# First-trip schedule of the macaron FFN phase: LayerNorm of the next block, expert and projection weight splits, tanh/SiLU order and third-expert matmul order on VectorE, ScalarE and TensorE

A Trainium2 kernel in raw Bass, reviewed for correctness before it was run.

## The reference

~~~python
import numpy as np
import jax
import jax.numpy as jnp
def _softmax(x, axis=-1):
    return jax.nn.softmax(x, axis=axis)
def _gelu(x):
    return jax.nn.gelu(x, approximate=True)
def _silu(x):
    return jax.nn.silu(x)
def _sigmoid(x):
    return jax.nn.sigmoid(x)
def _layernorm(x, axis=-1, eps=1e-05):
    m = jnp.mean(x, axis=axis, keepdims=True)
    v = jnp.var(x, axis=axis, keepdims=True)
    return (x - m) / jnp.sqrt(v + eps)
def _scatter_add(tgt, idx, src, axis=0):
    return tgt.at[idx].add(src)
def _segment_sum(src, seg, n):
    return jax.ops.segment_sum(src, seg, n)
kernel_name = 'mk_macaron_d1_jaxref_r8_adf06d'
def setup_inputs(seed: int=0):
    np.random.seed(seed)
    _w = jnp.asarray
    def _L0_attn_setup():
        import jax, jax.numpy as jnp
        import numpy as np
        HIDDEN = 256
        NUM_HEADS = 16
        NUM_KV_HEADS = 4
        HEAD_DIM = 128
        ROPE_BASE = 10000.0
        def apply_rope(x):
            B, H, S, D = x.shape
            half = D // 2
            inv_freq = 1.0 / ROPE_BASE ** (jnp.arange(half, dtype=jnp.float32) / half)
            ang = jnp.arange(S, dtype=jnp.float32)[:, None] * inv_freq[None, :]
            cos = jnp.cos(ang).astype(x.dtype)
            sin = jnp.sin(ang).astype(x.dtype)
            x1, x2 = (x[..., :half], x[..., half:])
            return jnp.concatenate([x1 * cos - x2 * sin, x1 * sin + x2 * cos], axis=-1)
        key = jax.random.key(seed)
        ks = jax.random.split(key, 6)
        B, S = (2, 256)
        sd = 1.0 / np.sqrt(HIDDEN)
        x = jax.random.normal(ks[0], (B, S, HIDDEN), dtype=jnp.float32)
        wq = jax.random.normal(ks[1], (NUM_HEADS * HEAD_DIM, HIDDEN), dtype=jnp.float32) * sd
        wk = jax.random.normal(ks[2], (NUM_KV_HEADS * HEAD_DIM, HIDDEN), dtype=jnp.float32) * sd
        wv = jax.random.normal(ks[3], (NUM_KV_HEADS * HEAD_DIM, HIDDEN), dtype=jnp.float32) * sd
        wo = jax.random.normal(ks[4], (HIDDEN, NUM_HEADS * HEAD_DIM), dtype=jnp.float32) * sd
        key_weights = jnp.ones((NUM_HEADS,), dtype=jnp.float32)
        return {'x': x, 'wq': wq, 'wk': wk, 'wv': wv, 'wo': wo, 'key_weights': key_weights}
    _L0_attn_in = _L0_attn_setup()
    def _L0_ffn_setup():
        import jax, jax.numpy as jnp
        import numpy as np
        TOP_K = 2
        EPS = 1e-06
        key = jax.random.key(seed)
        ks = jax.random.split(key, 5)
        B, S, D, E = (4, 256, 256, 8)
        sd = 1.0 / np.sqrt(D)
        return {'x': jax.random.normal(ks[0], (B, S, D), jnp.float32), 'router_w': jax.random.normal(ks[1], (D, E), jnp.float32) * sd, 'router_b': jnp.zeros((E,), jnp.float32), 'expert_w': jax.random.normal(ks[2], (E, D, D), jnp.float32) * sd, 'expert_b': jnp.zeros((E, D), jnp.float32), 'proj_w': jax.random.normal(ks[3], (D, D), jnp.float32) * sd, 'proj_b': jnp.zeros((D,), jnp.float32), 'norm_w': jnp.ones((D,), jnp.float32)}
    _L0_ffn_in = _L0_ffn_setup()
    _d = {'L0_attn_x': _L0_attn_in['x'], 'L0_attn_wq': _L0_attn_in['wq'], 'L0_attn_wk': _L0_attn_in['wk'], 'L0_attn_wv': _L0_attn_in['wv'], 'L0_attn_wo': _L0_attn_in['wo'], 'L0_attn_key_weights': _L0_attn_in['key_weights'], 'L0_ffn_router_w': _L0_ffn_in['router_w'], 'L0_ffn_router_b': _L0_ffn_in['router_b'], 'L0_ffn_expert_w': _L0_ffn_in['expert_w'], 'L0_ffn_expert_b': _L0_ffn_in['expert_b'], 'L0_ffn_proj_w': _L0_ffn_in['proj_w'], 'L0_ffn_proj_b': _L0_ffn_in['proj_b'], 'L0_ffn_norm_w': _L0_ffn_in['norm_w']}
    _x0 = _d['L0_attn_x']
    _d['L0_attn_x'] = jax.random.normal(jax.random.fold_in(jax.random.key(seed), 1), (4, 512, 256), dtype=_x0.dtype)
    del _x0
    return _d
def reference(L0_attn_x, L0_attn_wq, L0_attn_wk, L0_attn_wv, L0_attn_wo, L0_attn_key_weights, L0_ffn_router_w, L0_ffn_router_b, L0_ffn_expert_w, L0_ffn_expert_b, L0_ffn_proj_w, L0_ffn_proj_b, L0_ffn_norm_w):
    def _L0_attn_ref(x, wq, wk, wv, wo, key_weights):
        import jax, jax.numpy as jnp
        import numpy as np
        HIDDEN = 256
        NUM_HEADS = 16
        NUM_KV_HEADS = 4
        HEAD_DIM = 128
        ROPE_BASE = 10000.0
        def apply_rope(x):
            B, H, S, D = x.shape
            half = D // 2
            inv_freq = 1.0 / ROPE_BASE ** (jnp.arange(half, dtype=jnp.float32) / half)
            ang = jnp.arange(S, dtype=jnp.float32)[:, None] * inv_freq[None, :]
            cos = jnp.cos(ang).astype(x.dtype)
            sin = jnp.sin(ang).astype(x.dtype)
            x1, x2 = (x[..., :half], x[..., half:])
            return jnp.concatenate([x1 * cos - x2 * sin, x1 * sin + x2 * cos], axis=-1)
        B, S, _ = x.shape
        g = NUM_HEADS // NUM_KV_HEADS
        scale = HEAD_DIM ** (-0.5)
        q = (x @ wq.T).reshape(B, S, NUM_HEADS, HEAD_DIM).transpose(0, 2, 1, 3)
        k = (x @ wk.T).reshape(B, S, NUM_KV_HEADS, HEAD_DIM).transpose(0, 2, 1, 3)
        v = (x @ wv.T).reshape(B, S, NUM_KV_HEADS, HEAD_DIM).transpose(0, 2, 1, 3)
        q = apply_rope(q)
        k = apply_rope(k)
        k = jnp.repeat(k, g, axis=1)
        v = jnp.repeat(v, g, axis=1)
        k = k * key_weights[None, :, None, None]
        scores = jnp.einsum('bhqd,bhkd->bhqk', q, k) * scale
        causal = jnp.triu(jnp.ones((S, S), dtype=bool), k=1)
        scores = jnp.where(causal, -jnp.inf, scores)
        attn = jax.nn.softmax(scores, axis=-1)
        out = jnp.einsum('bhqk,bhkd->bhqd', attn, v)
        out = out.transpose(0, 2, 1, 3).reshape(B, S, NUM_HEADS * HEAD_DIM)
        return out @ wo.T
    def _L0_ffn_ref(x, router_w, router_b, expert_w, expert_b, proj_w, proj_b, norm_w):
        import jax, jax.numpy as jnp
        import numpy as np
        TOP_K = 2
        EPS = 1e-06
        B, S, D = x.shape
        E = router_b.shape[0]
        logits = jnp.einsum('bsd,de->bse', x, router_w) + router_b
        topk_vals, topk_idx = jax.lax.top_k(logits, TOP_K)
        topk_w = jax.nn.softmax(topk_vals, axis=-1)
        full_w = jnp.sum(jax.nn.one_hot(topk_idx, E, dtype=x.dtype) * topk_w[..., None], axis=-2)
        xf = x.reshape(-1, D)
        h = jnp.einsum('td,edf->etf', xf, expert_w) + expert_b[:, None, :]
        expert_out = jax.nn.silu(h)
        combined = jnp.einsum('etf,te->tf', expert_out, full_w.reshape(-1, E)).reshape(B, S, D)
        out = jnp.einsum('bsd,df->bsf', combined, proj_w) + proj_b
        y = x + out
        rms = jnp.sqrt(jnp.mean(y * y, axis=-1, keepdims=True) + EPS)
        return norm_w * (y / rms)
    x = L0_attn_x
    x = x + 0.5 * _L0_ffn_ref(_layernorm(x, axis=-1), L0_ffn_router_w, L0_ffn_router_b, L0_ffn_expert_w, L0_ffn_expert_b, L0_ffn_proj_w, L0_ffn_proj_b, L0_ffn_norm_w)
    x = x + _L0_attn_ref(_layernorm(x, axis=-1), L0_attn_wq, L0_attn_wk, L0_attn_wv, L0_attn_wo, L0_attn_key_weights)
    x = x + 0.5 * _L0_ffn_ref(_layernorm(x, axis=-1), L0_ffn_router_w, L0_ffn_router_b, L0_ffn_expert_w, L0_ffn_expert_b, L0_ffn_proj_w, L0_ffn_proj_b, L0_ffn_norm_w)
    return x
_drawn_inputs = setup_inputs
def setup_inputs(seed=0):
    import zlib
    import numpy as np
    out = dict(_drawn_inputs(seed))
    spreads = {'L0_attn_key_weights': (1.0, 0.2),
     'L0_ffn_router_b': (0.0, 0.1),
     'L0_ffn_expert_b': (0.0, 0.271),
     'L0_ffn_proj_b': (0.0, 0.1),
     'L0_ffn_norm_w': (1.0, 0.2)}
    factors = {}
    for name, (base, spread) in spreads.items():
        noise = np.random.default_rng([zlib.crc32(name.encode()), seed]).standard_normal(out[name].shape)
        drawn = base * np.exp(spread * noise) if base else spread * noise
        out[name] = jnp.asarray(drawn.astype(out[name].dtype))
    for name, factor in factors.items():
        out[name] = (out[name] * factor).astype(out[name].dtype)
    return out
~~~

## The kernel before

This version passed the check below.

Parts that the change does not touch are left out, as marked.

~~~python
from contextlib import ExitStack
import numpy as np
import concourse.bass as bass
from concourse import mybir
F32 = mybir.dt.float32
F32R = mybir.dt.float32r
U32 = mybir.dt.uint32
ALU = mybir.AluOpType
ACT = mybir.ActivationFunctionType
P = 128
D = 256
C = D // P
BATCH, SEQ = 4, 512
TOKENS = BATCH * SEQ
TILES = TOKENS // P
BT = SEQ // P
HEADS, KV, HD = 16, 4, 128
G = HEADS // KV
NR = G + 1
E = 8
LN_EPS = 1e-5
RMS_EPS = 1e-6
QKV = (G + 2) * HD
GW = C * QKV + G * D
COLS = C * E + C * D + E * C
ROWS = 2 * D + 2 * E + HEADS
BIG = 1e30
ROPE_BASE = 10000.0
# ... lines 29 to 34 left out
def ffn_phase(nc, tag, d, shared, step_sems, passed, first, split, out):
    x, ident, z, zh, zl, e_raw, wa_hi, wa_lo, cosT, sinT, ga, gb, gc, vT = shared
    raw_done, vt_done, wb_in, swap_in = step_sems
    with ExitStack() as ctx:
        def sb(name, shape, dt=F32):
            return ctx.enter_context(nc.sbuf_tensor(f"{tag}_{name}", shape, dt))
        def ps(name, shape):
            return ctx.enter_context(nc.psum_tensor(f"{tag}_{name}", shape, F32))
        def sem(name):
            return ctx.enter_context(nc.semaphore(f"{tag}_{name}"))
        e_hi, e_lo = sb("e_hi", [P, E, C * D], F32R), sb("e_lo", [P, E, C * D], F32R)
        cols = sb("cols", [P, COLS])
        r_raw = cols[:, 0:C * E].rearrange("p (c e) -> p c e", c=C)
        p_raw = cols[:, C * E:C * E + C * D].rearrange("p (c d) -> p c d", c=C)
        e_bias = cols[:, C * E + C * D:COLS]
        p_hi, p_lo = sb("p_hi", [P, C, D], F32R), sb("p_lo", [P, C, D], F32R)
        r_hl = sb("r_hl", [P, C, P], F32R)
        r_h0 = sb("r_h0", [P, C, P], F32R)
# ... lines 53 to 83 left out
        rows_in, cols_in, pick_in, pick_done = (sem(n) for n in ("rows_in", "cols_in", "pick_in", "pick_done"))
        e_hi_done, e_lo_done, p_split, r_split, setup, consts = (sem(n) for n in ("e_hi_done", "e_lo_done", "p_split", "r_split", "setup", "consts"))
        ln_stats, ln_aggr, ln_var, rstd_done, z_done = (sem(n) for n in ("ln_stats", "ln_aggr", "ln_var", "rstd_done", "z_done"))
        half_set = sem("half_set")
# ... lines 88 to 100 left out
        RING = len(ex_ps)
# ... lines 102 to 104 left out
        SUMS = (1, 2, 3, 5, 7)
        ACC = C * len(SUMS)
        PAIRS = C * 2
        GATE = 20
        LAST = BATCH - 1
        J0 = 0 if first else 1
        def block_of(j):
            return j - BATCH if isinstance(j, int) and j >= BATCH else j
        block = ctx.enter_context(nc.Block())
        @block.sync
# ... lines 115 to 170 left out
        def _(pool):
# ... lines 172 to 179 left out
            def residual(j):
                if first or not (isinstance(j, int) and j == 0):
                    pool.wait_ge(z_done, BT * (j - J0) + BT)
                pool.tensor_tensor(zres[:, bass.ds((j % 2) * BT, BT), :], z[:],
# ... lines 184 to 194 left out
            def add_rows(i):
                pool.wait_ge(xn_done, BT * i + BT)
                xb = x[:, bass.ds(i * BT, BT), :]
                pool.tensor_tensor(xb, xb, y[:], ALU.add).then_inc(x_done, 1)
            def body(i, prev, more):
                if more or first:
                    rstd(i + 1)
                if prev:
                    inverse_rms(i - 1)
                if first and not more:
                    scale_queries(i)
                for j, e in enumerate(SUMS if more else SUMS[:-1]):
                    for f in range(C):
                        n = C * e + f
                        if e < 4:
                            pool.wait_ge(mult_done, MULT0 + C * E * i + n + 1)
                        else:
                            pool.wait_ge(pair_done, PAIRS * i + C * (e // 2 - 2) + f + 1)
                        if j > 0:
                            pool.wait_ge(acc_done, ACC * i + C * (j - 1) + f + 1)
                        pool.tensor_tensor(acc[:, f, :], acc[:, f, :], u_ring[n % 4][:], ALU.add).then_inc(acc_done, 1)
                    if e == 3:
                        if first and more:
                            scale_queries(i)
                        if more:
                            residual(i + 1)
                        if prev:
                            add_rows(i - 1)
            if first:
# ... lines 224 to 236 left out
        def _(dve):
            dve.sem_inc(mult_done, MULT0)
            def norm_stats(j):
                b, k = block_of(j), (j - J0) * BT
                if isinstance(j, int) and j >= BATCH:
# ... lines 242 to 248 left out
                dve.tensor_scalar(ve[:], mv[:, :, 1], LN_EPS, None, ALU.add).then_inc(ln_var, 1)
            def norm_rows(j):
                b = block_of(j)
                dve.wait_ge(rstd_done, j - J0 + 1)
                if isinstance(j, int) and j > BATCH:
                    dve.wait_ge(tz_done, C * j)
                elif not isinstance(j, int) or j > 0:
                    dve.wait_ge(zres_done, j)
                for t in range(BT):
                    dve.tensor_scalar(z[:, t, :], x[:, bass.ds(b * BT + t, 1), :], mv[:, t, 0:1], rs[:, t:t + 1],
                                      ALU.subtract, ALU.mult).then_inc(z_done, 1)
            def z_rest(j):
                for c in range(C):
                    dve.wait_ge(zhi_done, C * (j - J0) + c + 1)
                    to = bass.ds(block_of(j) * SEQ, SEQ)
                    dve.tensor_tensor(zl[:, c, to], t_ps[c][:], zh[:, c, to].bitcast(F32), ALU.subtract).then_inc(zlo_done, 1)
            def gating(j):
                g = GATE * j
# ... lines 267 to 275 left out
                dve.wait_ge(gate, g + 6)
                dve.tensor_tensor(gap[:].unsqueeze(2), top[:, :, 0:1], top[:, :, 1:2], ALU.subtract).then_inc(gap_done, 1)
                for t in range(BT):
                    dve.max_index(topi[:, t, :], top[:, t, :], lg[:, t, :]).then_inc(gate, 1)
# ... lines 280 to 285 left out
                dve.wait_ge(tanh_done, j + 1)
                dve.tensor_scalar(w0[:], th[:], 0.5, 0.5, ALU.mult, ALU.add).then_inc(gate, 1)
                dve.tensor_scalar(w1[:], th[:], -0.5, 0.5, ALU.mult, ALU.add).then_inc(gate, 1)
                dve.wait_ge(gate, g + 15)
                dve.tensor_tensor(oh0[:], oh0[:], w0[:].unsqueeze(2).to_broadcast([P, BT, E]), ALU.mult).then_inc(gate, 1)
                dve.tensor_tensor(oh1[:], oh1[:], w1[:].unsqueeze(2).to_broadcast([P, BT, E]), ALU.mult).then_inc(gate, 1)
                dve.wait_ge(gate, g + 17)
                dve.tensor_tensor(full[:], oh0[:], oh1[:], ALU.add).then_inc(gate, 1)
                dve.wait_ge(gate, g + 18)
                dve.tensor_copy(full_hi[:], full[:]).then_inc(gate, 1)
                dve.wait_ge(gate, g + 19)
                dve.tensor_copy(fw[:, :, 0:E], full_hi[:].bitcast(F32)).then_inc(gate, 1)
                dve.tensor_tensor(fw[:, :, E:2 * E], full[:], full_hi[:].bitcast(F32), ALU.subtract).then_inc(fw_done, 1)
            def expert_rest(e):
                dve.wait_ge(e_hi_done, e + 1)
                dve.tensor_tensor(e_lo[:, e, :], e_raw[:, e, :], e_hi[:, e, :].bitcast(F32), ALU.subtract).then_inc(e_lo_done, 1)
            def sum_rest(i):
                for f in range(C):
                    dve.wait_ge(chi_done, C * i + f + 1)
                    dve.tensor_tensor(cl[:, f, :], acc[:, f, :], ch[:, f, :].bitcast(F32), ALU.subtract).then_inc(clo_done, 1)
            def add_residual(i, u):
                if u == 0:
                    dve.wait_ge(x_done, X0 + i)
                    dve.wait_ge(zres_done, i + 1)
                dve.wait_ge(y_done, 2 * i + u + 1)
                dve.tensor_tensor(y[:, 2 * u:2 * u + 2, :], w_ps[u][:].rearrange("p (t d) -> p t d", t=2),
                                  zres[:, bass.ds((i % 2) * BT + 2 * u, 2), :], ALU.add).then_inc(yadd_done, 1)
            def mean_square(i):
                dve.wait_ge(sq_done, BT * i + BT)
                dve.tensor_scalar(ms[:], ss[:], 1.0 / D, RMS_EPS, ALU.mult, ALU.add).then_inc(rms, 1)
            def scale_rows(i):
                dve.wait_ge(rr_done, i + 1)
                for t in range(BT):
                    dve.scalar_tensor_tensor(out=y[:, t, :], in0=y[:, t, :], scalar=rr[:, t:t + 1], in1=n_w,
                                             op0=ALU.mult, op1=ALU.mult).then_inc(xn_done, 1)
            def group_rest(i, half):
                part = slice(half * GW // 2, (half + 1) * GW // 2)
                dve.wait_ge(a_hi_done, 2 * i + half + 1)
                dve.tensor_tensor(a_lo[:, part], a_raw[:, part], a_hi[:, part].bitcast(F32), ALU.subtract).then_inc(a_lo_done, 1)
            def body(i, prev, more):
                gating(i)
                if prev:
                    sum_rest(i - 1)
                else:
                    for e in range(E // 2, E):
                        expert_rest(e)
                    dve.wait_ge(e_hi_done, E + 1)
                    dve.tensor_tensor(p_lo[:], p_raw, p_hi[:].bitcast(F32), ALU.subtract).then_inc(p_split, 1)
                if more or first:
                    norm_stats(i + 1)
                if prev:
                    add_residual(i - 1, 0)
                    add_residual(i - 1, 1)
                group_at = (E - 2, E - 1) if more else (2, 3)
                for e in range(E):
                    for f in range(C):
                        n = C * e + f
                        dve.wait_ge(silu_done, SILU0 + C * E * i + n + 1)
                        if f == 0:
                            dve.wait_ge(sel_done, E * i + e + 1)
                        if e in (3, 4, 5, 7):
                            dve.wait_ge(acc_done, ACC * i + C * (3 if e == 7 else e - 3) + f + 1)
                        if e == 6:
                            dve.wait_ge(pair_done, PAIRS * i + f + 1)
                        to = acc[:, f, :] if e == 0 else u_ring[n % 4][:]
                        dve.tensor_tensor(to, s_ring[n % 4][:], w_ps[e % 2][:], ALU.mult).then_inc(mult_done, 1)
                    if e == 0 and prev:
                        mean_square(i - 1)
                    if e == 0 and (more or first):
                        norm_rows(i + 1)
                    if e == 2 and prev:
                        scale_rows(i - 1)
                    if e == 4 and (more or first):
                        z_rest(i + 1)
                    if e in (5, 7):
                        dve.wait_ge(mult_done, MULT0 + C * E * i + C * e + C)
                        for f in range(C):
                            even, odd = u_ring[(C * (e - 1) + f) % 4], u_ring[(C * e + f) % 4]
                            dve.tensor_tensor(odd[:], odd[:], even[:], ALU.add).then_inc(pair_done, 1)
                    if first and e in group_at:
                        group_rest(i, group_at.index(e))
                if not more:
                    dve.wait_ge(pair_done, PAIRS * i + PAIRS)
                    dve.wait_ge(acc_done, ACC * i + ACC - C)
                    for f in range(C):
                        dve.tensor_tensor(acc[:, f, :], acc[:, f, :], u_ring[(C * (E - 1) + f) % 4][:], ALU.add).then_inc(acc_done, 1)
            if not first:
                expert_rest(0)
            dve.memset(fw[:], 0.0).then_inc(setup, 1)
            dve.memset(r_hl[:].bitcast(F32), 0.0).then_inc(setup, 1)
            dve.memset(r_h0[:].bitcast(F32), 0.0).then_inc(setup, 1)
            if first:
                dve.wait_ge(x_in[0], 16)
                norm_stats(0)
            dve.wait_ge(cols_in, 16)
            dve.wait_ge(setup, 3)
            dve.tensor_copy(r_hl[:, :, 0:E], r_raw).then_inc(r_split, 1)
            dve.tensor_copy(r_h0[:, :, 0:E], r_raw).then_inc(r_split, 1)
            dve.wait_ge(r_split, 2)
            dve.tensor_tensor(r_hl[:, :, E:2 * E], r_raw, r_hl[:, :, 0:E].bitcast(F32), ALU.subtract).then_inc(r_split, 1)
            if first:
                norm_rows(0)
                z_rest(0)
            for e in range(0 if first else 1, E // 2):
                expert_rest(e)
            dve.wait_ge(pick_in, 16)
            dve.tensor_copy(pick[:], pick_raw).then_inc(pick_done, 1)
            dve.wait_ge(rows_in, 16)
            dve.tensor_scalar(n_w, n_w, 0.5, None, ALU.mult).then_inc(consts, 1)
            if first:
                dve.tensor_scalar(kw, kw, -float(HD) ** -0.5, None, ALU.mult).then_inc(consts, 1)
# ... lines 397 to 405 left out
            if first:
                norm_stats(BATCH + 1)
            add_residual(LAST, 0)
            if first:
                norm_rows(BATCH + 1)
            add_residual(LAST, 1)
            for u in range(2):
                half = slice(2 * u, 2 * u + 2)
                dve.wait_ge(sq_done, BT * LAST + 2 * u + 2)
                dve.tensor_scalar(ms[:, half], ss[:, half], 1.0 / D, RMS_EPS, ALU.mult, ALU.add).then_inc(rms, 1)
            if first:
                z_rest(BATCH + 1)
            for u in range(2):
                dve.wait_ge(rr_done, LAST + u + 1)
                for t in (2 * u, 2 * u + 1):
                    dve.scalar_tensor_tensor(out=y[:, t, :], in0=y[:, t, :], scalar=rr[:, t:t + 1], in1=n_w,
                                             op0=ALU.mult, op1=ALU.mult).then_inc(xn_done, 1)
                dve.wait_ge(xn_done, BT * LAST + 2 * u + 2)
                xb = x[:, LAST * BT + 2 * u:LAST * BT + 2 * u + 2, :]
                dve.tensor_tensor(xb, xb, y[:, 2 * u:2 * u + 2, :], ALU.add).then_inc(x_done, 1)
        @block.scalar
        def _(act):
            act.sem_inc(silu_done, SILU0)
            def z_lead(j):
                for c in range(C):
                    act.wait_ge(tz_done, C * (j - J0) + c + 1)
                    act.activation(zh[:, c, bass.ds(block_of(j) * SEQ, SEQ)], t_ps[c][:], ACT.Copy).then_inc(zhi_done, 1)
            def logits_out(j):
                act.wait_ge(rout_done, j + 1)
                act.activation(rT[:], t_ps[0][0:2 * E, :], ACT.Copy).then_inc(rT_done, 1)
            def half_tanh(j):
                act.wait_ge(gap_done, j + 1)
                act.activation(th[:], gap[:], ACT.Tanh, scale=0.5).then_inc(tanh_done, 1)
            def weights_out(j):
                act.wait_ge(tw_done, j + 1)
                act.activation(wT[:], t_ps[0][0:2 * E, :], ACT.Copy).then_inc(wT_done, 1)
            def expert_lead(e):
                if first:
                    act.wait_ge(e_in[e], 16)
                act.activation(e_hi[:, e, :], e_raw[:, e, :], ACT.Copy).then_inc(e_hi_done, 1)
            def silu(i, e):
                for f in range(C):
                    n = C * e + f
                    act.wait_ge(ex_done, C * E * i + n + 1)
                    act.wait_ge(mult_done, C * E * i + n + 1)
                    act.activation(s_ring[n % 4][:], ex_ps[n % RING][:], ACT.Silu,
                                   bias=e_bias[:, n:n + 1]).then_inc(silu_done, 1)
            def sum_lead(i):
                for f in range(C):
                    act.wait_ge(acc_done, ACC * i + ACC - C + f + 1)
                    act.activation(ch[:, f, :], acc[:, f, :], ACT.Copy).then_inc(chi_done, 1)
            def squares(i):
                for t in range(BT):
                    act.wait_ge(yadd_done, 2 * i + t // 2 + 1)
                    act.activation(sq[:, t, :], y[:, t, :], ACT.Square, accum_out=ss[:, t:t + 1]).then_inc(sq_done, 1)
            def group_lead(i, half):
                if half == 0:
                    act.wait_ge(a_scaled, C * i + C)
                    if not (isinstance(i, int) and i == 0):
                        act.wait_ge(a_out, 32 * i)
                part = slice(half * GW // 2, (half + 1) * GW // 2)
                act.activation(a_hi[:, part], a_raw[:, part], ACT.Copy).then_inc(a_hi_done, 1)
            def step_out(k):
                act.wait_ge(ex_done, C * E * BATCH + k + 1)
                if k < NR:
                    if k == 0:
                        act.wait_ge(a_lo_done, C * KV)
                    act.activation(raw[k], ex_ps[k % RING][:], ACT.Copy).then_inc(raw_done, 1)
                else:
                    act.activation(vT[:], ex_ps[k % RING][:], ACT.Copy).then_inc(vt_done, 1)
            def body(i, prev, more):
                if first or prev:
                    logits_out(i)
                silu(i, 0)
                if not (first or prev):
                    logits_out(i)
                silu(i, 1)
                half_tanh(i)
                if prev:
                    sum_lead(i - 1)
                else:
                    for e in range(E // 2, E):
                        expert_lead(e)
                    act.activation(p_hi[:], p_raw, ACT.Copy).then_inc(e_hi_done, 1)
                weights_out(i)
                if prev:
                    squares(i - 1)
                group_at = (E - 3, E - 2) if more else (2, 3)
                for e in range(2, E):
                    silu(i, e)
                    if e == 4 and (more or first):
                        z_lead(i + 1)
                    if first and e in group_at:
                        group_lead(i, group_at.index(e))
            if not first:
                expert_lead(0)
            act.wait_ge(half_set, 2)
            act.activation(warm[:, 2], warm[:, 0], ACT.Silu).then_inc(half_set, 1)
            if first:
                z_lead(0)
            for e in range(0 if first else 1, E // 2):
                expert_lead(e)
            act.wait_ge(cols_in, 16)
            body(0, False, True)
            with act.Fori(1, LAST) as i:
                body(i, True, True)
            body(LAST, True, False)
            if first:
                step_out(0)
                step_out(1)
            sum_lead(LAST)
            squares(LAST)
            if first:
                z_lead(BATCH + 1)
                for k in range(2, NR + 1):
                    step_out(k)
        @block.tensor
        def _(pe):
            def transpose_z(j):
                pe.wait_ge(z_done, BT * (j - J0) + BT)
                if isinstance(j, int) and j > BATCH:
                    pe.wait_ge(zlo_done, C * j)
                for c in range(C):
                    for t in range(BT):
                        r = pe.transpose(t_ps[c][:, t * P:(t + 1) * P], z[:, t, c * P:(c + 1) * P], ident[:])
                    r.then_inc(tz_done, 1)
            def router(j):
                if first or not (isinstance(j, int) and j == 0):
                    pe.wait_ge(zlo_done, C * (j - J0) + C)
                b = bass.ds(j * SEQ, SEQ)
# ... lines 536 to 544 left out
            def weights_T(j):
# ... lines 546 to 548 left out
                r.then_inc(tw_done, 1)
            def expert(i, e):
                if isinstance(i, int) and i == 0:
                    pe.wait_ge(e_lo_done, e + 1)
                for f in range(C):
# ... lines 554 to 562 left out
                    r.then_inc(ex_done, 1)
            def select(i, e, prev):
                if e == 0:
                    pe.wait_ge(wT_done, i + 1)
                if e < 2 and prev:
                    pe.wait_ge(yadd_done, 2 * (i - 1) + e + 1)
                if e >= 2:
                    pe.wait_ge(mult_done, MULT0 + C * E * i + C * (e - 1))
                pe.matmul(w_ps[e % 2][:], pick[:, e, :], wT[:], start=True, stop=True).then_inc(sel_done, 1)
            def project(i):
                if isinstance(i, int) and i == LAST:
                    pe.wait_ge(mult_done, MULT0 + C * E * BATCH)
                pe.wait_ge(clo_done, C * i + C)
                for u in range(2):
                    for t in range(2):
                        tok = slice((2 * u + t) * P, (2 * u + t + 1) * P)
                        o = w_ps[u][:, t * D:(t + 1) * D]
                        for f in range(C):
                            pe.matmul(o, ch[:, f, tok], p_hi[:, f, :], start=(f == 0), stop=False)
                            pe.matmul(o, ch[:, f, tok], p_lo[:, f, :], start=False, stop=False)
                            r = pe.matmul(o, cl[:, f, tok], p_hi[:, f, :], start=False, stop=(f == C - 1))
                    r.then_inc(y_done, 1)
            def step_project(k):
                if k < RING:
                    pe.wait_ge(silu_done, C * E * BATCH + k + 1)
                else:
                    pe.wait_ge(raw_done, k - RING + 1)
                (hi, lo), w = ((wa_hi, wa_lo), k) if k < 2 else (wb, k - 2)
                w = slice(w * HD, (w + 1) * HD)
                for c in range(C):
                    pe.matmul(ex_ps[k % RING][:], hi[:, c, w], zh[:, c, 0:SEQ], start=(c == 0), stop=False)
                    pe.matmul(ex_ps[k % RING][:], hi[:, c, w], zl[:, c, 0:SEQ], start=False, stop=False)
                    r = pe.matmul(ex_ps[k % RING][:], lo[:, c, w], zh[:, c, 0:SEQ], start=False, stop=(c == C - 1))
                r.then_inc(ex_done, 1)
            def body(i, prev, more):
                if first or prev:
                    router(i)
                    expert(i, 0)
                    logits_back(i)
                    expert(i, 1)
                else:
                    expert(i, 0)
                    pe.wait_ge(r_split, 3)
                    router(i)
                    expert(i, 1)
                    logits_back(i)
                if prev:
                    expert(i, 2)
                weights_T(i)
                if prev:
                    project(i - 1)
                else:
                    pe.wait_ge(pick_done, 1)
                select(i, 0, prev)
                if not prev:
                    expert(i, 2)
                expert(i, 3)
                select(i, 1, prev)
                if more or first:
                    transpose_z(i + 1)
                select(i, 2, prev)
                expert(i, 4)
                select(i, 3, prev)
                expert(i, 5)
                select(i, 4, prev)
                expert(i, 6)
                select(i, 5, prev)
                select(i, 6, prev)
                expert(i, 7)
                select(i, 7, prev)
            if first:
                pe.wait_ge(ident_in, 16)
                transpose_z(0)
                pe.wait_ge(r_split, 3)
            body(0, False, True)
            pe.wait_ge(p_split, 1)
            with pe.Fori(1, LAST) as i:
                body(i, True, True)
            body(LAST, True, False)
            if first:
                pe.wait_ge(wa_in, 32)
                pe.wait_ge(zlo_done, C * (BATCH + 1))
                step_project(0)
                step_project(1)
            project(LAST)
            if first:
                transpose_z(BATCH + 1)
                pe.wait_ge(wb_in, 32)
                for k in range(2, NR + 1):
                    step_project(k)
def attention_phase(nc, d, shared, step_sems, passed, split):
    x, ident, z, zh, zl, _, wa_hi, wa_lo, cosT, sinT, ga, gb, gc, vT = shared
    raw_done, vt_done, wb_in, swap_in = step_sems
    wb, raw, swap = step_buffers(ga, gb, gc)
    with ExitStack() as ctx:
        def sb(name, shape, dt=F32):
            return ctx.enter_context(nc.sbuf_tensor(f"at_{name}", shape, dt))
        def ps(name, shape):
            return ctx.enter_context(nc.psum_tensor(f"at_{name}", shape, F32))
        def sem(name):
            return ctx.enter_context(nc.semaphore(f"at_{name}"))
        STEPS = KV * BATCH
        OFF = [P * (i * (i + 1) // 2) for i in range(BT)]
        TRI = OFF[-1] + BT * P
        QT = (3, 2, 0, 1)
        FILL = (((0, 0, 4 * P),), ((1, 0, 3 * P), (3, 3 * P, P)), ((2, 0, 2 * P),))
        NF = len(FILL)
        FCOL, FLEN = (0, SEQ, 2 * SEQ), (SEQ, SEQ, 2 * P)
# ... lines 671 to 689 left out
        PLACE = {3: (0, 0), 2: (1, 0), 0: (1, 3 * P), 1: (2, 0)}
# ... lines 691 to 699 left out
        NORMS = ((0, BATCH - 2, pj), (1, BATCH - 1, pj), (2, 0, sc[:2]))
        EARLY = 3
# ... lines 702 to 705 left out
        BANK = {K: 0, Q0: 1, V: 0, Q1: 1, VT: 0, Q2: 1, Q3: 1}
        OUT_BANK = (1, 0)
        QFILL = (K, Q0, Q1, Q2, Q3)
        NEXT = (Q1, V, "W0", "W1", Q2, Q3, "K", "Q0", VT)
        BEFORE = 3
        FULL, BASE = len(NEXT), BEFORE + len(NEXT) - 2
        TAIL = BASE + FULL * (STEPS - 3)
        def proj_fill(t, k):
            if isinstance(t, int) and t == 0:
                return BEFORE
            if k in (K, Q0):
                if isinstance(t, int) and t < 3:
                    return 1 + k if t == 1 else BEFORE + 5 + k
                return BASE + FULL * (t - 3) + 7 + k
            if isinstance(t, int) and t == 1:
# ... lines 721 to 730 left out
        def _(sp):
# ... lines 732 to 739 left out
            FIRST, LATER = slice(0, 2 * HD), slice(2 * HD, QKV)
# ... lines 741 to 767 left out
        def _(pool):
            def rest(s, r):
                pool.wait_ge(qh_done, NR * s + r + 1)
                to, lead = ((kl, kh) if r == 0 else (ql, qh))
                k = bass.ds(s % 2, 1) if r == 0 else slice(r - 1, r)
                pool.tensor_tensor(to[:, k, :], rot[r % 2][:].unsqueeze(1), lead[:, k, :].bitcast(F32),
                                   ALU.subtract).then_inc(ql_done, 1)
            def rotate(s, r):
                if r >= 2:
# ... lines 777 to 811 left out
        def _(dve):
            dve.sem_inc(wa_in, WA0)
            dve.sem_inc(lo_done, LO0)
            dve.sem_inc(ol_done, OL0)
            def norm_stats(k, b, banks):
                if k == 2:
                    dve.wait_ge(xu_done, 2 * (STEPS - BATCH + b + 1))
# ... lines 819 to 824 left out
                dve.tensor_scalar(ve[:, k], mv[:, k, :, 1], LN_EPS, None, ALU.add).then_inc(ln_var, 1)
            def norm_rows(k, b, banks):
                dve.wait_ge(rstd_done, k + 1)
                if k == 1:
                    dve.wait_ge(tz_done, C)
                for t in range(BT):
                    dve.tensor_scalar(z[:, t, :], x[:, b * BT + t, :], mv[:, k, t, 0:1], rs[:, k, t:t + 1],
                                      ALU.subtract, ALU.mult).then_inc(z_done, 1)
            def z_rest(k, b, banks):
                for c in range(C):
                    dve.wait_ge(zhi_done, C * k + c + 1)
                    to = slice(b * SEQ, (b + 1) * SEQ)
                    dve.tensor_tensor(zl[:, c, to], banks[c][:], zh[:, c, to].bitcast(F32), ALU.subtract).then_inc(zlo_done, 1)
            def mask_min(n, h):
                for k, i in enumerate(QT):
# ... lines 840 to 855 left out
            def prob_rest(n, h, k):
                dve.wait_ge(hi_done, NF * n + k + 1)
                cols = slice(FCOL[k], FCOL[k] + FLEN[k])
                dve.tensor_tensor(ptl[h % 2][:, cols], pt[(NF * h + k) % 2][:, 0:FLEN[k]], pth[h % 2][:, cols].bitcast(F32),
                                  ALU.subtract).then_inc(lo_done, 1)
            def out_rest(n, h):
                dve.wait_ge(oh_done, n + 1)
                dve.tensor_tensor(ol[:, h, :], o_ps[:], oh[:, h, :].bitcast(F32), ALU.subtract).then_inc(ol_done, 1)
            def value_rest(s):
                dve.wait_ge(vh_done, s + 1)
                dve.tensor_tensor(vl[:].rearrange("p t d -> p (t d)"), pj[BANK[VT]][:],
                                  vh[:].rearrange("p t d -> p (t d)").bitcast(F32), ALU.subtract).then_inc(vl_done, 1)
            def add_output(s, part=0):
                for u in range(2):
# ... lines 870 to 872 left out
            def step(s, first, last):
                for h in range(G):
                    n = G * s + h
                    h1, h2 = (h + 1) % G, (h + 2) % G
                    more1, more2 = not last or h + 1 < G, not last or h + 2 < G
                    if more2:
                        mask_min(n + 2, h2)
# ... lines 880 to 882 left out
                    if first and h < 2:
                        norm_rows(*NORMS[h])
                    if last and h == 2:
                        norm_rows(*NORMS[2])
                    if more2:
                        normalise(n + 2, h2)
                    if h == 0 and not first:
                        add_output(s - 1)
                    if last and h == 0:
                        norm_stats(*NORMS[2])
                    if h == G - 1 and last:
                        add_output(s)
# ... lines 895 to 911 left out
            def early_rest(r):
                to, lead = (kl[:, 0, :], kh[:, 0, :]) if r == 0 else (ql[:, r - 1, :], qh[:, r - 1, :])
                dve.wait_ge(qh_done, r + 1)
                dve.tensor_tensor(to, rot[r % 2][:], lead.bitcast(F32), ALU.subtract).then_inc(ql_done, 1)
            early_cos(0)
            early_sum(0)
# ... lines 918 to 926 left out
            mask_min(0, 0)
            norm_stats(*NORMS[0])
            normalise(0, 0)
            mask_min(1, 1)
            prob_rest(0, 0, 0)
            prob_rest(0, 0, 1)
            norm_stats(*NORMS[1])
            normalise(1, 1)
            prob_rest(0, 0, 2)
# ... lines 936 to 942 left out
        def _(act):
# ... lines 944 to 952 left out
            def rotated_lead(s, r):
                act.wait_ge(sum_done, NR * s + r + 1)
                to = kh[:, bass.ds(s % 2, 1), :] if r == 0 else qh[:, r - 1:r, :]
                act.activation(to, rot[r % 2][:].unsqueeze(1), ACT.Copy).then_inc(qh_done, 1)
            def value_out(s):
# ... lines 958 to 978 left out
            def step(s, first, ahead):
                for h in range(G):
                    n = G * s + h
                    h1, h2 = (h + 1) % G, (h + 2) % G
                    more1, more2 = ahead or h + 1 < G, ahead or h + 2 < G
                    if more2:
                        exps(n + 2, h2, QT[:1])
# ... lines 986 to 1039 left out
        def _(pe):
# ... lines 1041 to 1052 left out
            def project(s, fill, col):
                b = bass.ds((s % BATCH) * SEQ, SEQ)
                (hi, lo), col = (wa, col) if col < 2 * HD else (wb, col - 2 * HD)
                w = slice(col, col + HD)
                bank = pj[BANK[fill]][:]
# ... lines 1058 to 1062 left out
            def key(t):
                pe.wait_ge(wa_in, 32 * (t // BATCH) + WA0)
                if isinstance(t, int) and t == 2:
                    pe.wait_ge(vt_done, 2)
                elif not isinstance(t, int) or t > 2:
                    pe.wait_ge(xu_done, 2 * (t - 3) + 2)
                project(t, K, 0)
# ... lines 1070 to 1130 left out
            def output(s, heads=range(G)):
                pe.wait_ge(wo_in, 32 * (s // BATCH) + 32)
                pe.wait_ge(ol_done, OL0 + G * s + heads[-1] + 1)
                for u in range(2):
                    if isinstance(s, int) and s == STEPS - 1:
                        pe.wait_ge(xu_done, 2 * (s if heads[0] else s - 1) + u + 1)
                    elif isinstance(s, int) and s == STEPS - 2:
                        if u == 0:
                            pe.wait_ge(raw_done, NR * STEPS)
                        else:
                            pe.wait_ge(vl_done, STEPS)
                    elif u == 0:
                        pe.wait_ge(raw_done, NR * (s + 2) + 3)
                    else:
                        pe.wait_ge(vt_done, s + 3)
                    for t in range(2):
# ... lines 1147 to 1153 left out
            def step(s, first, ahead):
                for h in range(G):
                    n = G * s + h
                    h1, h2 = (h + 1) % G, (h + 2) % G
                    more1, more2 = ahead or h + 1 < G, ahead or h + 2 < G
                    if more2:
                        scores(n + 2, s if h + 2 < G else s + 1, h2)
                    if more1:
                        transpose_p(n + 1, h1, (0, 1))
# ... lines 1163 to 1198 left out
def macaron_kernel(nc, d, out):
    with ExitStack() as ctx:
        shared = [ctx.enter_context(nc.sbuf_tensor(name, shape, dt)) for name, shape, dt in (
# ... lines 1202 to 1215 left out
        step_sems = [ctx.enter_context(nc.semaphore(n)) for n in
# ... lines 1217 to 1219 left out
        passed = ctx.enter_context(nc.semaphore("passed"))
        split = nc.dram_tensor("attn_split", [KV, 2, P, GW], F32, kind="Internal").ap()
# ... lines 1222 to 1241 left out
def kernel(**inputs):
# ... lines 1243 to 1265 left out
    d = {k: nc.dram_tensor(f"in_{k}", v.shape, mybir.dt.from_np(v.dtype), kind="ExternalInput").ap() for k, v in arrays.items()}
    out = nc.dram_tensor("out_x", (TOKENS, D), F32, kind="ExternalOutput").ap()
# ... lines 1268 to 1271 left out
~~~

## The change

In the first trip of the FFN phase there is no previous block to finish, so VectorE and ScalarE have slack while the router and gating chain runs. The change uses it by taking LayerNorm statistics of block 1 before the gating and normalising block 1 right after it. The hi/lo splits of experts 4 to 7 and of the projection weights are spread around the gate transposes and the first multiplies. ScalarE runs the gating tanh one SiLU chunk earlier and evacuates the transposed gates before the last weight leads, and TensorE always issues expert 2 before the gate transpose. The steady-state and last trips are meant to keep their order.

~~~diff
--- before.py
+++ after.py
@@ -322,21 +322,21 @@
                 part = slice(half * GW // 2, (half + 1) * GW // 2)
                 dve.wait_ge(a_hi_done, 2 * i + half + 1)
                 dve.tensor_tensor(a_lo[:, part], a_raw[:, part], a_hi[:, part].bitcast(F32), ALU.subtract).then_inc(a_lo_done, 1)
             def body(i, prev, more):
+                if not prev:
+                    norm_stats(i + 1)
                 gating(i)
                 if prev:
                     sum_rest(i - 1)
-                else:
-                    for e in range(E // 2, E):
-                        expert_rest(e)
-                    dve.wait_ge(e_hi_done, E + 1)
-                    dve.tensor_tensor(p_lo[:], p_raw, p_hi[:].bitcast(F32), ALU.subtract).then_inc(p_split, 1)
-                if more or first:
-                    norm_stats(i + 1)
-                if prev:
+                    if more or first:
+                        norm_stats(i + 1)
                     add_residual(i - 1, 0)
                     add_residual(i - 1, 1)
+                else:
+                    norm_rows(i + 1)
+                    expert_rest(4)
+                    expert_rest(5)
                 group_at = (E - 2, E - 1) if more else (2, 3)
                 for e in range(E):
                     for f in range(C):
                         n = C * e + f
@@ -350,10 +350,15 @@
                         to = acc[:, f, :] if e == 0 else u_ring[n % 4][:]
                         dve.tensor_tensor(to, s_ring[n % 4][:], w_ps[e % 2][:], ALU.mult).then_inc(mult_done, 1)
                     if e == 0 and prev:
                         mean_square(i - 1)
-                    if e == 0 and (more or first):
+                    if e == 0 and prev and (more or first):
                         norm_rows(i + 1)
+                    if e == 0 and not prev:
+                        expert_rest(6)
+                        expert_rest(7)
+                        dve.wait_ge(e_hi_done, E + 1)
+                        dve.tensor_tensor(p_lo[:], p_raw, p_hi[:].bitcast(F32), ALU.subtract).then_inc(p_split, 1)
                     if e == 2 and prev:
                         scale_rows(i - 1)
                     if e == 4 and (more or first):
                         z_rest(i + 1)
@@ -442,10 +447,10 @@
             def expert_lead(e):
                 if first:
                     act.wait_ge(e_in[e], 16)
                 act.activation(e_hi[:, e, :], e_raw[:, e, :], ACT.Copy).then_inc(e_hi_done, 1)
-            def silu(i, e):
-                for f in range(C):
+            def silu(i, e, chunks=range(C)):
+                for f in chunks:
                     n = C * e + f
                     act.wait_ge(ex_done, C * E * i + n + 1)
                     act.wait_ge(mult_done, C * E * i + n + 1)
                     act.activation(s_ring[n % 4][:], ex_ps[n % RING][:], ACT.Silu,
@@ -478,19 +483,24 @@
                     logits_out(i)
                 silu(i, 0)
                 if not (first or prev):
                     logits_out(i)
-                silu(i, 1)
-                half_tanh(i)
+                silu(i, 1, (0,))
                 if prev:
+                    silu(i, 1, (1,))
+                    half_tanh(i)
                     sum_lead(i - 1)
+                    weights_out(i)
+                    squares(i - 1)
                 else:
-                    for e in range(E // 2, E):
-                        expert_lead(e)
+                    half_tanh(i)
+                    silu(i, 1, (1,))
+                    expert_lead(4)
+                    expert_lead(5)
+                    weights_out(i)
+                    expert_lead(6)
+                    expert_lead(7)
                     act.activation(p_hi[:], p_raw, ACT.Copy).then_inc(e_hi_done, 1)
-                weights_out(i)
-                if prev:
-                    squares(i - 1)
                 group_at = (E - 3, E - 2) if more else (2, 3)
                 for e in range(2, E):
                     silu(i, e)
                     if e == 4 and (more or first):
@@ -605,18 +615,15 @@
                     pe.wait_ge(r_split, 3)
                     router(i)
                     expert(i, 1)
                     logits_back(i)
-                if prev:
-                    expert(i, 2)
+                expert(i, 2)
                 weights_T(i)
                 if prev:
                     project(i - 1)
                 else:
                     pe.wait_ge(pick_done, 1)
                 select(i, 0, prev)
-                if not prev:
-                    expert(i, 2)
                 expert(i, 3)
                 select(i, 1, prev)
                 if more or first:
                     transpose_z(i + 1)
~~~

## The check

The check is the build for the chip, then a run in the instruction-level simulator with its race detector on. The run must end, and the outputs must be finite and agree with the reference within bounds. The ways it can end:

A. it passes
B. a data race: two accesses to the same memory (SBUF, PSUM or DRAM) that nothing orders, a PSUM bank conflict among them
C. a semaphore race: a wait that different increments can meet, or an increment or clear that is not ordered with a wait and can change what the wait sees
D. deadlock or hang: instructions wait on each other for ever, whether the build finds the cycle, the simulator stops, or the run times out
E. NaN or inf turns up in an output or on the way
F. wrong values: finite, but they differ from the reference by more than the check allows
G. a read of memory that was never written or still holds another tile's data, or an access out of bounds
H. the build refuses the kernel: no space, an operand or instruction that the hardware rules do not allow, or a check of the builder such as low-precision accumulation
I. the chip stops the program with an error

## The review, before the run

**Trips with `prev`.** These are unchanged.
- VectorE still runs `gating`, `sum_rest`, `norm_stats`, `add_residual`, with `norm_rows` after e=0.
- ScalarE runs the two SiLU chunks back to back, then `half_tanh`, `sum_lead`, `weights_out`, `squares`, as before.
- TensorE already issued `expert(i, 2)` before `weights_T(i)` there.

Only `body(0, False, True)` differs, in both phases.

**z overwritten earlier (riskiest).** `norm_rows(1)` now writes `z` before any multiply. Its only guards are `rstd_done` and `dve.wait_ge(zres_done, j)`; it does not wait on `tz_done`.
- Pool's `residual(0)` is covered by zres_done >= 1.
- In the first phase `transpose_z(0)` is covered transitively. `z_rest(0)` on VectorE waited for `zhi_done`, ScalarE incremented that after `tz_done`, and all of this precedes `body(0)`.
- In the second phase block 0 was transposed in the attention phase.

**ve, mv, rs.**
- `norm_stats(1)` overwrites `ve` and `mv`. `norm_rows(0)` already waited for `rstd_done`, so Pool has read `ve`.
- Pool's `rstd(1)` overwrites `rs` only after `ln_var` from `norm_stats(1)`, which follows `norm_rows(0)` and its z_done → tz_done → zhi_done chain.
- The Vector page says the engine's drain does not make a same-engine read-after-write safe. Here `norm_rows` re-reads `mv` only after the `ln_var`/`rstd_done` round trip.

**x of block 1.** `norm_stats(1)` runs before gating, so it needs the `x_in` wait for block 1. That wait is not in the visible lines. The old body had no `x_in` wait visible between its start and `norm_stats`; `expert_rest` waits on `e_hi_done`. It must therefore sit in a helper or before `body(0)`. This place deserves the least trust.

**t_ps.** `transpose_z(1)` can now fire before the e=0 multiplies. It still follows `weights_T(0)`, which consumes gating's `fw`, and `select(0)`, which waits `wT_done`. Gating's and ScalarE's reads of `t_ps` are therefore over. Later TensorE work has its own waits: `select(2)` needs MULT0+2, and `expert(4)` needs e_lo_done >= 5.

**Counts.**
- `e_hi_done`: ScalarE order is 0..3, 4, 5, 6, 7, then `p_hi`, total 9. VectorE waits 5, 6, 7, 8, then E+1 = 9, in that order.
- `e_lo_done` rises in expert order. `p_split` gets one increment, awaited before TensorE's loop.
- `silu_done` stays n = 0, 1, 2, 3; `ex_done` stays in order of n.

**Deadlock trace, trip 0.**
1. TensorE issues router, experts 0 and 1 and `logits_back`. ScalarE does `logits_out` and SiLU n=0,1,2 with no wait on gating.
2. VectorE raises `gap_done`; `half_tanh` needs only that. VectorE finishes `fw`.
3. `expert(0,2)` (n=4,5) needs e_lo_done >= 3 and banks freed by early SiLUs. With a ring of four that is n=0,1, both before `half_tanh`. A ring of two would need n=2,3; n=3 follows `half_tanh`, whose input no longer depends on TensorE.
4. `norm_rows(1)` needs Pool's `rstd(1)`, the first operation of Pool's body. `expert_rest(4)` and `(5)` need leads that precede `weights_out`.
5. `weights_T` → `weights_out` → `select(0)` → e=0 multiplies. `expert_rest(6)` and `(7)` wait for leads after `weights_out`, which have only input-DMA waits.
6. `expert(6)` waits e_lo_done >= 7, raised after e=0. `select(2)` waits for two multiplies. SiLU n=4 waits for one multiply. No cycle appears.

**Other checks.** `norm_stats(i + 1)` without `more or first` is safe because trip 0 always has `more`. `p_hi` and `p_lo` are ready before `project(0)`. `zres` half 1 has no earlier reader, and `residual(1)` waits `z_done`. Tanh between two SiLUs can cost table loads only if the loaded table set lacks it. Arithmetic, shapes, dtypes and allocations are unchanged.

Chances: A 0.88, B 0.04, C 0.01, D 0.04, E 0.005, F 0.01, G 0.005, H 0.005, I 0.005.

Forecast: A

## The result

The version passed the check.

## Which parts matter

Each of these was run through the same check:

- the change without its part at lines 326 to 326 (from `gating(i)`) of the kernel before: deadlocked ("DeadlockException: Deadlock detected! / simulate(): machine quiescent with 27 timeline(s) still parked — deadlock: /   core 0 I-1055: parked on SemWait { wait: SyncWait { sync_type: semaphore, id: 141, ant_name: Some("f1_mult_done"), wait_mode: sem_ge_imm, wait_value: Some(5), wait_reg: None }, receive_overhead_ns: 8 }")
- the change without its part at lines 329 to 339 (from `else:`) of the kernel before: failed with a data race ("RaceCondition: Single-core race (core 0) / READ(f1_st) without proper synchronization with prior op WRITE(f1_st) which is DVE instruction #65, but this READ is only synchronized with DVE instructions through #59. / Prior Instruction I-439 : DVE BNStats out=[dt.float32@f1_st_set:[[24, 128], [1, 6]]] in=[dt.float32@x_set+1024:[[4096, 128], [1, 256]]]  update:S[f1_ln_stats]++1")
- the change without its part at lines 354 to 356 (from `if e == 0 and (more or first):`) of the kernel before: failed with a data race ("RaceCondition: Single-core race (core 0) / WRITE(z) without proper synchronization with prior op READ(z) which is PE instruction #71, but this WRITE is only synchronized with PE instructions through #57. / Prior Instruction I-1458 :  PE Matmult wait:S[f1_z_done]>=8 out=[dt.float32@f1_t0_set:[[512, 128], [1, 128]]] in=[dt.float32@ident_set:[[128, 128], [1, 128]], dt.float32@z_set:[[1024, 128], [1, 128]]] start_tensor_calc=True stop_tensor_calc=True is_transpose=True tile_size=(128, 128) tile_position=(0, 0) ")

## Why

Only the first trip, `body(0, False, True)`, behaves differently. In it the change moves work. It must keep each absolute count and run each moved call once. The three runs cover the VectorE parts.

**Statistics, once and early.** `norm_stats(i + 1)` now runs before `gating(i)` when `not prev`. Without that insertion trip 0 has no statistics of block 1. `norm_rows(1)` then waits at `dve.wait_ge(rstd_done, j - J0 + 1)`. Pool's `rstd(1)`, which must supply that increment, has no statistics to work from; its lines are left out. VectorE never reaches the e=0 multiplies that follow in its code.

The run ends quiescent, with a waiter on `f1_mult_done` at 5. The printed wait that gives 5 is `act.wait_ge(mult_done, C * E * i + n + 1)` with n=4, ScalarE's first chunk of expert 2. This takes the ring of four to imply MULT0 = 4, since the value of MULT0 is not shown.

**Statistics, not twice.** With the old `else:` part restored, trip 0 calls `norm_stats(1)` both before and after gating. The second call's writes to `f1_st` are read without cover. `ln_stats` had already been raised by the first call, so a wait with a count fixed by the block index (that wait is in lines left out) would be met too soon.

The numbers fit the second call. The BNStats is DVE #65. Four `expert_rest` subtractions and `p_lo` would be #60 to #64, which puts the end of gating at #59. That is also how far the reader is ordered: `p_hi` follows `weights_out`, which depends on `fw_done` through `tw_done`. The VectorE skill page says the engine's drain does not make a same-engine read after write safe and that AWS's compiler treats one as needing a semaphore, so program order does not excuse this.

**Normalised rows, once.** `norm_rows(1)` guards its writes to `z` with `rstd_done` and `dve.wait_ge(zres_done, j)` only. In the first phase, block 0's transposes are ordered before it through `z_rest(0)`, `zhi_done` and `tz_done`. Nothing orders it after `transpose_z(1)`, and it does not need that while it runs once.

With the e=0 part left out, the old condition still holds in trip 0 and the rows are written again after the multiplies. The detector reports that write against a transpose with `wait:S[f1_z_done]>=8`, which is `transpose_z(1)`: BT * 1 + BT = 8. The write is ordered only through PE #57. That fits `select(0)`, seen through `sel_done`, if `expert(0, 3)` issues twelve matmuls and `select(1)` follows. The transpose is then #71.

The same left-out part also holds `expert_rest(6)`, `expert_rest(7)` and `p_lo`. Without them `expert(0, 6)` would lack its `e_lo_done` count of 7. The race came first, so that hang is not run.

**ScalarE and TensorE order.** No run above leaves these parts out, so this is reading. `half_tanh(0)` needs only `gap_done`. SiLU n=0 to 3 need their `ex_done` counts and, if MULT0 is 4, no more of `mult_done` than its preset. `weights_out` precedes `silu(i, 2)`, and this matters. SiLU n=4 needs a multiply, which needs `select(0)`, which waits `wT_done`. Placing `silu(i, 2)` ahead of `weights_out` would close a cycle (not run). `select(0)` also keeps `transpose_z(1)` behind ScalarE's read of `t_ps[0]`.

**Not settled.** The wait for block 1 of `x`, the value of RING, Pool's `rstd` and the middle of `norm_stats` are left out. The pass shows they suffice, not how.

## On a chip

The pass does not show whether the new order is faster: the skill page "ScalarE: Activation LUTs" gives a cost for each switch between table sets. Whether a Tanh between two SiLU chunks adds a switch is shown nowhere above.

## The review in hindsight

The forecast was right. The step that decided it was on `z`: "Its only guards are `rstd_done` and `dve.wait_ge(zres_done, j)`; it does not wait on `tz_done`." The review then ordered block 0's transposes before the write through `zhi_done`. The run that wrote `z` a second time raced with `transpose_z(1)`, which shows that no guard orders such a write after that transpose.

The trace of trip 0 was also sound. It placed `norm_rows(1)` behind Pool's `rstd(1)`, which is the link that the first run breaks.

There is one real gap. The review never stated that each moved call must occur exactly once in trip 0, although this is what all three runs turn on: once a missing call, twice a repeated one. It noted that dropping `more or first` was safe, but did not set the new `not prev` branches against the added `prev` conditions. The diff shows both: `if e == 0 and prev and (more or first):` beside the new `norm_rows(i + 1)`, and `norm_stats(i + 1)` moved under `if prev:`.

The place it trusted least, the `x_in` wait of block 1, lies in lines left out, and the pass shows it was covered.

## What to carry to other kernels

When a peeled first trip gets its own order, list each moved call and count it per trip: it must run as often as the semaphore counts assume, here once, neither zero times nor twice. With semaphore counts fixed by the block index, a missing call left its waiters parked, and a repeated call met its old count and lost its protection. For a buffer rewritten earlier than before, name the next reader as well as the last one, since the existing guard may cover only the last one.
